# A change to a kernel

A Trainium2 kernel in raw Bass. Each change is traced through the code before it is run; then its result is given, and at the end why.

## The inputs

From the reference program:

~~~python
kernel_name = 'mk_decoder_postln_d4_seqx_r8_7cb74f'
~~~

The reference program's inputs, by name, type and shape:

~~~text
x: float32 [4, 256, 128]
ctx_768: float32 [4, 1601, 96]
mask_BxS2_bf1: bool [4, 1601]
L0_attn_WQ: float32 [128, 128]
L0_attn_WK: float32 [128, 128]
L0_attn_WV: float32 [128, 128]
L0_xattn_Wq: float32 [128, 128]
L0_xattn_Wk: float32 [96, 128]
L0_xattn_Wv: float32 [96, 128]
L0_xattn_Wo: float32 [128, 128]
L0_ffn_Ws1: float32 [128, 64]
L0_ffn_Ws2: float32 [64, 128]
L0_ffn_W1: float32 [8, 128, 64]
L0_ffn_W2: float32 [8, 64, 128]
L0_ffn_Wr: float32 [128, 8]
L1_attn_Wq: float32 [128, 128]
L1_attn_Wk: float32 [128, 128]
L1_attn_Wv: float32 [128, 128]
L1_attn_g_scale: float32 []
L1_xattn_Wq: float32 [128, 128]
L1_xattn_bq: float32 [128]
L1_xattn_Wk: float32 [96, 128]
L1_xattn_bk: float32 [128]
L1_xattn_Wv: float32 [96, 128]
L1_xattn_bv: float32 [128]
L1_ffn_router_prob: float32 [4, 256, 4]
L1_ffn_norm_w: float32 [128]
L1_ffn_norm_b: float32 [128]
L1_ffn_q_w: float32 [128, 128]
L1_ffn_q_b: float32 [128]
L1_ffn_k_w: float32 [128, 128]
L1_ffn_k_b: float32 [128]
L1_ffn_v_w: float32 [128, 128]
L1_ffn_v_b: float32 [128]
L1_ffn_o_w: float32 [128, 128]
L1_ffn_o_b: float32 [128]
L2_attn_Wq: float32 [128, 128]
L2_attn_Wk: float32 [128, 128]
L2_attn_Wv: float32 [128, 128]
L2_attn_Wo: float32 [128, 128]
L2_attn_bo: float32 [128]
L2_attn_gamma: float32 [128]
L2_attn_beta: float32 [128]
L2_xattn_Wq: float32 [128, 128]
L2_xattn_bq: float32 [128]
L2_xattn_Wk: float32 [96, 128]
L2_xattn_bk: float32 [128]
L2_xattn_Wv: float32 [96, 128]
L2_xattn_bv: float32 [128]
L2_xattn_W1: float32 [128, 256]
L2_xattn_b1: float32 [256]
L2_xattn_W2: float32 [256, 128]
L2_xattn_b2: float32 [128]
L2_ffn_gate_w: float32 [8, 128]
L2_ffn_gate_b: float32 [8]
L2_ffn_up_w: float32 [8, 408, 128]
L2_ffn_up_b: float32 [8, 408]
L2_ffn_gp_w: float32 [8, 408, 128]
L2_ffn_gp_b: float32 [8, 408]
L2_ffn_down_w: float32 [8, 128, 408]
L2_ffn_down_b: float32 [8, 128]
L3_attn_in_proj_w: float32 [4, 384, 128]
L3_attn_in_proj_b: float32 [4, 384]
L3_attn_out_proj_w: float32 [4, 128, 128]
L3_attn_out_proj_b: float32 [4, 128]
L3_attn_ffn1_w: float32 [4, 512, 128]
L3_attn_ffn1_b: float32 [4, 512]
L3_attn_ffn2_w: float32 [4, 128, 512]
L3_attn_ffn2_b: float32 [4, 128]
L3_attn_ln1_w: float32 [4, 128]
L3_attn_ln1_b: float32 [4, 128]
L3_attn_ln2_w: float32 [4, 128]
L3_attn_ln2_b: float32 [4, 128]
L3_attn_final_w: float32 [128]
L3_attn_final_b: float32 [128]
L3_xattn_Wq: float32 [128, 1024]
L3_xattn_Wk: float32 [96, 1024]
L3_xattn_Wv: float32 [96, 1024]
L3_xattn_Wo: float32 [1024, 128]
L3_xattn_bo: float32 [128]
L3_ffn_weight_q: int8 [128, 128]
L3_ffn_weight_scale: float32 [128]
L3_ffn_bias: float32 [128]
~~~

## The kernel

This version passes the check below. Parts that the changes do not touch are left out, as marked.

~~~python
from contextlib import ExitStack
import numpy as np
import concourse.bass as bass
from concourse import mybir
F32 = mybir.dt.float32
F32R = mybir.dt.float32r
BF16 = mybir.dt.bfloat16
I8 = mybir.dt.int8
U8 = mybir.dt.uint8
I32 = mybir.dt.int32
ALU = mybir.AluOpType
ACT = mybir.ActivationFunctionType
AX = mybir.AxisListType
NB, T, D = 4, 256, 128
NKEY, CD = 1601, 96
CR = CD + 2
NKT = 13
KPAIRS = 7
MW = 401
BIG = float(2.0 ** 100)
C8 = 8 ** -0.5
LN_EPS = 1e-5
CH = [0, 400, 800, 1199]
CHN = 402
KC, KW = [0, 400, 800, 1199], [400, 400, 399, 402]
KT0 = [128 * k for k in range(12)] + [NKEY - 128]
NLAYER = 17
FE, FT, NE = 408, 102, 8
L3A, L3T, L3X, L3F = 10, 14, 15, 16
CROSS = (1, 7)
SELF = (3, 5, 10, 11, 12, 13)
CAUSAL = (10, 11, 12, 13)
BEFORE_LAYER = {L: L - 1 for L in range(1, 17)}
BEFORE_LAYER.update({10: 9, 15: 13})
MAGIC = 12582912.0
def slots(d):
    return (32, 1) if d == 8 else (64, 1)
def layer_columns():
    lay = []
    def add(**kw):
        off, got = 0, {}
        for k, n in kw.items():
            got[k] = (off, n)
            off += n
        got["_n"] = off
        lay.append(got)
    add(q=128, k=128, v=128, band=512)
    add(q=512, k=128, v=128, o=128, qv=4, lo=2, tail=1, ts=1024, kb=1, tm=128, seln=128, seld=128)
    add(s1=64, w1=512, s2=128, w2=512, r=8, idx=16)
    add(q=512, k=512, wq=128, wk=128, v=128, qv=4, kv=4, lo=2, g=1, seln=128, seld=128)
    add(q=128, k=128, v=128, qb=1)
    add(q=512, k=512, v=128, o=128, qv=4, kv=4, lo=2, nw=1, nb=1, mt=256, mr=256, vb=128, ob=128, seln=128, seld=128)
    add(q=128, k=128, v=128, o=128, bo=128, ga=128, be=128)
    add(q=512, k=128, v=128, qv=4, lo=2, tail=1, ts=1024, kb=1, w1=256, b1=2, w2=256, b2=128, seln=128, seld=128)
    for _ in range(2):
        add(gp=NE // 2 * FE, up=NE // 2 * FE, dn=NE // 2 * 4 * 128, gb=16, ub=16, gw=8, gwb=8, idx=16)
    for _ in range(4):
        add(q=512, k=512, v=128, o=128, qv=4, kv=4, lo=2, f1=512, f2=512, f1b=4, l1w=1, l1b=1, l2w=1, l2b=1,
            vb=128, ob=128, f2b=128, qc=1024, kc=256, cma=256, cm2=128, fw=128, fb=128, seln=128, seld=128)
    add(qt=1024, kt=8 * CD)
    add(bo=128, ta=16 * CD, v=1024, o=2048, tail=1)
    add(ws=128, bi=128)
    return lay
LAY = layer_columns()
SLOT_COLS = [max(LAY[i]["_n"] for i in range(p, NLAYER, 2)) for p in range(2)]
SHARED = {kind: name for name, kinds in {
# ... lines 67 to 84 left out
def dma_place(kind, *key):
    if kind == "w":
        return (key[0] % 2,)
    if kind in ("ctx", "mask"):
        return (key[-1] % 2,)
    return () if kind == "stored" else key
class Dry:
    def matmul(self, *a, **k):
        return self
    def transpose(self, *a, **k):
        return self
    def activation(self, *a, **k):
        return self
    def copy(self, *a, **k):
        return self
    def tensor_copy(self, *a, **k):
        return self
    def tensor_scalar(self, *a, **k):
        return self
    def tensor_tensor(self, *a, **k):
        return self
    def scalar_tensor_tensor(self, *a, **k):
        return self
    def tensor_reduce(self, *a, **k):
        return self
    def tensor_tensor_reduce(self, *a, **k):
        return self
    def reciprocal(self, *a, **k):
        return self
    def bn_stats(self, *a, **k):
        return self
    def bn_aggr(self, *a, **k):
        return self
    def memset(self, *a, **k):
        return self
    def affine_select(self, *a, **k):
        return self
    def dma_start(self, *a, **k):
        return self
    def then_inc(self, *a):
        return self
class Signals:
    def __init__(self, order):
        self.order, self.sems, self.value, self.total = order, {}, {}, {}
        self.counting = True
class Lane:
    def __init__(self, name, eng, book):
        self.name, self.eng, self.book = name, eng, book
        self.made, self.at, self.known, self.latest = 0, -1, {}, None
    def steps(self):
        for i, (n, a) in enumerate(self.book.order):
            self.at = i
            yield n, a
    def sig(self, kind, *key):
        book, by = self.book, 16 if self.name == "sync" else 1
        self.made += 1
        self.latest = (kind, *key)
        if by == 16:
            kind = "_".join([kind, *map(str, dma_place(kind, *key))])
        kind = SHARED.get(kind, kind)
        if book.counting:
            owner, total = book.total.get(kind, (self.name, 0))
            assert owner == self.name and self.latest not in book.value, self.latest
            book.total[kind] = (owner, total + by)
            lane = kind if by == 16 else self.name
            book.value[self.latest] = (kind, total + by, lane, self.made, self.at)
            return None, by
        return book.sems[kind], by
    def tick(self):
        return self.sig(self.name + "_step", self.made)
    def wait_ge(self, kind, *key):
        book = self.book
        if book.counting:
            return
        name, value, lane, place, at = book.value[(kind, *key)]
        assert at <= self.at, (kind, key, book.order[self.at])
        if self.known.get(lane, 0) < place:
            self.known[lane] = place
            self.eng.wait_ge(book.sems[name], value)
class Plan:
    def __init__(self):
        self.order, self.chains, self.turn = [], {b: [] for b in range(NB)}, 0
    def go(self, n, *a):
        self.order.append((n, a))
    def pop(self, n=1):
        for _ in range(n):
            for _ in range(NB):
                c = self.chains[self.turn % NB]
                self.turn += 1
                if c:
                    self.order.append(c.pop(0))
                    break
    def flush(self, b):
        self.order += self.chains[b]
        self.chains[b] = []
    def drain(self):
        while any(self.chains.values()):
            self.pop()
def weights(p, L):
    if L < NLAYER:
        p.go("load", L)
def chain(L, b):
    ln = [("ln", (L, b, 0))]
    xt = [("xt", (L, b))]
# ... lines 189 to 207 left out
def before_heads(L, b):
    xt, vv = [("xt", (L, b))], [("vv", (L, b))]
    if L == 3:
        return xt + vv + [("rows3", (b,)), ("turn3", (b,))]
    return [("st", (L, b)), ("ln", (L, b, 0))] + xt + vv
# ... lines 213 to 224 left out
        c += [("ln", (L, b, 2)), ("aff13", (b,)), ("ln", (L, b, 3))]
    return c
def cross_layer(p, L):
    units = [(L, b, g) for b in range(NB) for g in range(4)]
    chunks = [(qt, j) for qt in range(2) for j in range(4)]
    def keys(b, j0, n):
        for j in range(j0, j0 + n):
            if b < NB:
                p.go("kp", L, b, j)
    def spread(i):
        for j in range(4):
            if i < 16:
                p.go("sp", *units[i], j)
    def queries(i):
        if i < 16:
            p.go("qp", *units[i])
    def values(b):
        for j in range(4):
            if b < NB:
                p.go("vx", L, b, j)
    def mask(b):
        if L == 1 and b < NB:
            p.go("mask", b)
    def most(i, h):
        if i < 16:
            p.go("mx", *units[i], h, *todo[h].pop(0))
    def weigh(i, k):
        if k >= 0:
            p.go("av", *units[i], k)
        elif k < -1 and i:
            _, b, g = units[i - 1]
            p.go("av", L, b, g, NKT + 1 + k)
            if k == -2:
                p.go("oc", L, b, g)
                if g == 3:
                    p.chains[b] += behind_heads(L, b)
    p.go("tables", L)
    p.go("ctx", L, 0)
    p.go("ctx", L, 1)
    p.go("xt", L, 0)
    mask(0)
    keys(0, 0, 4)
    for i in range(2):
        spread(i)
        queries(i)
    values(0)
    todo = [list(chunks), list(chunks)]
    for _ in range(8):
        most(0, 0)
        most(0, 1)
    p.go("mr", *units[0])
    p.go("mq", *units[0])
    for i, (_, b, g) in enumerate(units):
        todo = [list(chunks), list(chunks)]
        for half in range(14):
            k, own = half // 2, half % 2
            weigh(i, half - 3)
            most(i + 1, 1 - own)
            p.go("sc", L, b, g, k, 2 * own)
            p.go("sc", L, b, g, k, 2 * own + 1)
            if half in (4, 9):
                most(i + 1, own)
        p.pop()
        if g == 2:
            keys(b + 1, 2, 2)
        spread(i + 2)
        if i + 1 < 16:
            p.go("mr", *units[i + 1])
        queries(i + 2)
        if i + 1 < 16:
            p.go("mq", *units[i + 1])
        if g == 0:
            values(b + 1)
        if g == 1:
            if b + 1 < NB:
                p.go("xt", L, b + 1)
            mask(b + 1)
            keys(b + 1, 0, 2)
        if g == 3 and b + 2 < NB:
            p.go("ctx", L, b + 2)
    weigh(16, -3)
    weigh(16, -2)
def self_layers(p, layers):
    units = [(L, b, g) for L in layers for b in range(NB) for g in range(4)]
    n = len(units)
    def project(i):
        if i < n:
            L, b, g = units[i]
            if g == 0:
                p.flush(b)
                if b == 3 and L > L3A:
                    weights(p, L + 1)
            p.go("pj", L, b, g)
    def most(i, h):
        if i < n:
            L, b, g = units[i]
            if L == 5:
                if h == 0:
                    p.go("ms", L, b, g, 0)
                    p.go("ms", L, b, g, 1)
            elif L == 3:
                p.go("ms", L, b, g, 2 * h)
                p.go("ms", L, b, g, 2 * h + 1)
            else:
                for j in ((0,), (1, 2))[h]:
                    p.go("mc", L, b, g, j)
    def weigh(i, k):
        if i >= 0:
            p.go("as", *units[i], k)
# ... lines 334 to 369 left out
def last_cross(p):
    L = L3X
    units = [(b, q) for b in range(NB) for q in range(8)]
    def ready(i):
        b, q = units[i]
        if q == 0:
            p.flush(b)
            p.go("xt", L, b)
            p.go("split", b)
    def most(i, j):
        if i < 32:
            p.go("mx15", *units[i], j)
    def values(i, j):
        if i < 32:
            p.go("v15", *units[i], j)
# ... lines 385 to 496 left out
CU = [(L, b, g) for L in CROSS for b in range(NB) for g in range(4)]
SU = [(L, b, g) for L in SELF for b in range(NB) for g in range(4)]
XU = [(b, q) for b in range(NB) for q in range(8)]
X_TO_Z = [(5, 0), (13, 2)] + [(L, n) for L in CAUSAL for n in (0, 1)]
Z_TO_Z = [(6, 0)]
BANKS = {"sc": ("C", 1), "ss": ("S", 1), "sc15": ("S4", 1), "mx": ("D", 1), "mx15": ("M", 2), "av": ("A", 1), "as": ("A", 1),
         "av15": ("A", 1), "s4": ("S", 1)}
BANKS.update({n: ("M", 1) for n in (
    "xt", "xt2", "qk0", "v0", "s0", "t0", "av0", "vv", "pj", "ms", "mc", "ml", "ov", "on3", "out1",
    "w17", "out7", "r2", "h2", "g2", "out2", "rows3", "turn3", "q4", "k4", "v4", "s4b", "s4c", "t4", "av4", "q6", "k6", "v6", "t6", "c6",
    "a6", "out5", "out6", "gate", "ex", "down", "out10", "f1", "f2", "tab", "qp15", "mr15", "v15", "out15", "t16", "out16")})
FREED = {"xt": "xT", "xt2": "xT2", "qk0": "qk0_copied", "v0": "v0_copied", "s0": "scores0", "t0": "p0_copied", "kp": "keys_low", "sp": "keys", "qp": "q_rounded", "mx": "chunk_max", "mr": "q_max", "vx": "values", "vv": "values_self", "ms": "head_max",
         "mc": "head_max", "ml": "q_max_self", "ov": "heads_out", "on3": "sum_out", "out1": "sum_out", "out5": "sum_out",
         "out6": "sum_out", "out7": "sum_out", "out2": "sum_out", "out16": "sum_out", "av0": "sum_out", "out10": "x1",
         "w17": "hidden7", "r2": "logits2", "h2": "relu2", "g2": "gated2", "rows3": "rows3_copied", "turn3": "qk3", "q4": "q4_copied",
         "k4": "k4_copied", "v4": "v4_copied", "s4": "exp4", "s4b": "exp4", "s4c": "exp4", "t4": "p4_copied", "av4": "sum_out4",
         "q6": "exp_q6", "k6": "exp_k6", "v6": "v6_copied", "t6": "t6_copied", "c6": "c6_copied", "a6": "a6_copied",
         "gate": "exp_gate", "ex": "product", "down": "acc", "f1": "hidden", "f2": "x2", "tab": "table", "qp15": "q_split",
         "mx15": "chunk_max15", "mr15": "q_max15", "v15": "values15", "out15": "acc15", "t16": "q16_copied", "sc": "p", "ss": "p_self",
         "sc15": "p15"}
BANKS.update({n: ("E", 1) for n in ("kp", "sp", "qp", "mr", "vx")})
def banks(n, a):
    if n in ("xt", "ov") and a[0] in CROSS or n in ("out1", "w17", "out7"):
        return "E", 1
    return BANKS[n]
# ... lines 522 to 535 left out
def decoder(nc, A, out):
    order = make_order()
    book = Signals(order)
    with ExitStack() as ctx:
        def sb(name, cols, dt=F32, rows=128):
            return ctx.enter_context(nc.sbuf_tensor(name, [rows, cols], dt))
        def ps(name, cols):
            return ctx.enter_context(nc.psum_tensor(name, [128, cols], F32))
# ... lines 544 to 546 left out
        X = sb("X", NB * T)
# ... lines 548 to 552 left out
        xT_, z_, xb_, sm_ = [[sb(f"{n}{b}", c) for b in range(NB)] for n, c in (("xT", T), ("z", T), ("xb", T), ("sm", 192))]
# ... lines 554 to 557 left out
        P = sb("P", 4096)
        k_high, k_low = ks[3], sb("k_low", NKEY, F32R)
        qbd = [sb(f"qbd{i}", 1024, F32R) for i in range(3)]
        qbd5 = [ks[3][:, 512 * i:512 * i + 512] for i in range(2)]
        Mx5 = [ctxs[0][:, 256 * i:256 * i + 256] for i in range(2)]
        XO = ctxs[1][:, 0:NB * T]
        qsl = [qbd[0][:, T * i:T * i + T] for i in range(3)]
        tqs, hq = [sb(f"tqs{i}", 512) for i in range(2)], sb("hq", 1024, F32R)
        hqs = [hq[:, 512 * i:512 * i + 512] for i in range(2)]
        tqc, hqc = tqs[0][:, 0:T], qbd[1][:, 0:T]
        turn_k = [(qbd[2][:, 256 * g:256 * g + 128], qbd[2][:, 256 * g + 128:256 * g + 256]) for g in range(4)]
        turn_mask, mask_rows = hq[:, 804:932], [hq[:, 0:CHN], hq[:, CHN:2 * CHN], qbd[1][:, 512:512 + CHN], cmr[:, :]]
        part = [sb(f"part{i}", 32) for i in range(2)]
        Mx = [sb(f"Mx{i}", 256) for i in range(2)]
        O_ = [sb(f"O{i}", 1024) for i in range(2)]
        On_, rden_ = [sb(f"On{i}", T) for i in range(NB)], sb("rden", T)
        tmp = [sb(f"tmp{b}", 1792) for b in range(NB)]
        tiles = {"S": ((3, 4), (5, 6)), "M": ((0,), (1,), (2,)), "S4": ((3,), (4,), (5,), (6,)), "C": ((0,), (1,), (2,)),
                 "D": ((3, 4), (5, 6)), "E": ((3,), (4,), (5,), (6,)), "A": ((7,),)}
        tile_of, users_before, turn, user = {}, {}, dict.fromkeys(tiles, 0), {}
        def assign(n, a, pool, i, key):
            of = tiles[pool][turn[pool] % len(tiles[pool])]
            turn[pool] += 1
            tile_of[(n, *a, i)] = a_tile[:, :] if pool == "A" else bank_tile[:, 512 * of[0]:512 * of[-1] + 512]
            users_before[(n, *a, i)] = [user[k] for k in of if k in user]
            for k in of:
                user[k] = key
# ... lines 585 to 599 left out
        def W(L, name, rows=128):
            o, n = LAY[L][name]
            return wslot[L % 2][0:rows, o:o + n]
        def xrow(b):
            return X[:, b * T:(b + 1) * T]
        def v2(ap):
            return ap.rearrange("p (t d) -> p t d", t=2)
        def wide(ap):
            return ap.unsqueeze(1).to_broadcast([128, 2, 128])
        def cross_unit(L, b, g):
            c = CU.index((L, b, g))
            return c, ks[c % 3], qsl[c % 3]
        def self_unit(L, b, g):
            s = SU.index((L, b, g))
            return s, ks[s % 3], qbd5[s % 2] if L == 5 else qbd[s % 3]
        def heads_of(L):
            return (64, 2, 16) if L == 5 else (32, 4, 8)
        def v_cross(b):
            return Vb[b % 2][:, :].rearrange("p (k h e) -> p k h e", k=NKT, h=16)
        def v_self(L, b):
            if L == 5:
                return Vs[b][:, 0:272].rearrange("p (k h e) -> p k h e", k=2, h=8)
            return Vs[b][:, :].rearrange("p (k h e) -> p k h e", k=2, h=16)
        def p_cross(c, k, r):
            i = (4 * (KPAIRS * c + k) + r) % 8
            return P[:, 512 * i:512 * i + 512]
        def p_self(s, k):
            i = (2 * s + k) % 4
            return P[:, 1024 * i:1024 * i + 1024]
        def p_last(v, k):
            i = (13 * v + k) % 8
            return P[:, 512 * i:512 * i + 512]
        def last_keys(b):
            return ks[2 * (b % 2)], ks[2 * (b % 2) + 1]
        def total15(v):
            return tmp[1 + v % 2][:, 1024:1536]
        def o15(v):
            return tmp[3 * (v % 2)][:, 1024:1280]
        def expert_tiles(e, b):
            i = (4 * e + b) % 2
            return tmp[i][:, 0:1024].rearrange("p (k n) -> p k n", k=4), tmp[2 + i][:, 0:1024].rearrange("p (k n) -> p k n", k=4)
        def weights4(b):
            return tmp[(b + 2) % 4][:, 0:1664]
        def tensor(T_):
            pe = T_.eng
            def bank(n, *a, i=0):
                for done in users_before[(n, *a, i)]:
                    T_.wait_ge(*done)
                return tile_of[(n, *a, i)]
            def rows_out(m, lhs, rhs):
                for i in range(2):
                    for k in range(len(lhs)):
                        last = pe.matmul(m[:, 128 * i:128 * i + 128], lhs[k][:, 128 * i:128 * i + 128], rhs[k], start=(k == 0),
                                         stop=(k == len(lhs) - 1))
                return last
            def source(L, b):
                T_.wait_ge("w", L)
                T_.wait_ge("xT_masked" if L == 5 else "xT", L, b)
                return xT_[b][:, :]
            for n, a in T_.steps():
# ... lines 660 to 663 left out
                elif n in ("xt", "xt2"):
# ... lines 665 to 667 left out
                    if normed:
                        T_.wait_ge("norm", L, b, 0 if n == "xt" else 1)
                    elif L:
                        T_.wait_ge("x", BEFORE_LAYER[L], b)
# ... lines 672 to 682 left out
                elif n == "s0":
                    b, = a
                    T_.wait_ge("qk0_copied", b)
                    m = bank(n, b)
                    pe.matmul(m[:, 0:256], tmp[b][:, 0:128], tmp[b][:, 256:512], start=True, stop=True)
# ... lines 688 to 698 left out
                elif n == "av0":
                    b, = a
                    T_.wait_ge("p0_copied", b)
                    T_.wait_ge("v0_copied", b)
                    rows_out(bank(n, b), [tmp[b][:, 0:256], tmp[b][:, 256:512]],
# ... lines 704 to 1086 left out
                elif n == "mx15":
                    b, q, j = a
                    T_.wait_ge("keys15", b)
                    T_.wait_ge("q_high", b, q)
                    qq, kh = qbd[XU.index((b, q)) % 3], last_keys(b)[0]
                    for i in range(2):
# ... lines 1093 to 1113 left out
                elif n == "sc15":
# ... lines 1115 to 1120 left out
                    pe.matmul(m, kh[0:CD, s0:s0 + 128], qq[0:CD, 512:1024], start=False, stop=False)
                    pe.matmul(m, kl[0:CD, s0:s0 + 128], qq[0:CD, 0:512], start=False, stop=True).then_inc(*T_.sig("sc15_mm", *a))
                elif n == "av15":
                    b, q, k = a
# ... lines 1125 to 1155 left out
        def scalar(S):
            act = S.eng
            for n, a in S.steps():
                if n in ("xt", "xt2"):
# ... lines 1160 to 1163 left out
                    if L == 5 or L in CAUSAL:
                        S.wait_ge("w", L)
                        sc, bi = ("nw", "nb") if L == 5 else ("l1w", "l1b") if n == "xt" else ("l2w", "l2b")
                        act.activation(xT_[b][:, :], m[:, 0:T], ACT.Identity, bias=W(L, bi), scale=W(L, sc)).then_inc(
                            *S.sig(done, *a))
                    else:
                        act.copy(xT_[b][:, :], m[:, 0:T]).then_inc(*S.sig(done, *a))
                elif n == "qk0":
                    S.wait_ge("qk0_mm", *a)
                    act.copy(tmp[a[0]][:, 0:512], tile_of[(n, *a, 0)]).then_inc(*S.sig("qk0_copied", *a))
                elif n == "v0":
                    S.wait_ge("v0_mm", *a)
                    act.copy(tmp[a[0]][:, 512:768], tile_of[(n, *a, 0)][:, 0:256]).then_inc(*S.sig("v0_copied", *a))
                elif n == "s0":
                    b, = a
# ... lines 1179 to 1183 left out
                elif n == "t0":
                    S.wait_ge("t0_mm", *a)
                    act.copy(tmp[a[0]][:, 0:512], tile_of[(n, *a, 0)]).then_inc(*S.sig("p0_copied", *a))
                elif n == "kp":
                    L, b, j = a
# ... lines 1189 to 1192 left out
                elif n == "sp":
                    L, b, g, j = a
                    c, kk, _ = cross_unit(L, b, g)
                    S.wait_ge("w", L)
                    S.wait_ge("sp_mm", *a)
                    if c >= 3:
                        S.wait_ge("sc_mm", *CU[c - 3], KPAIRS - 1, 3)
                    act.activation(kk[:, KC[j]:KC[j] + KW[j]], tile_of[(n, *a, 0)][:, 0:KW[j]], ACT.Identity, bias=W(L, "kb")).then_inc(
                        *S.sig("keys", *a))
                elif n == "qp":
                    L, b, g = a
                    c = CU.index(a)
                    col, m = W(L, "qv")[:, g:g + 1], tile_of[(n, *a, 0)]
                    S.wait_ge("w", L)
                    S.wait_ge("qp_mm", *a)
                    if c:
                        S.wait_ge("q_slots", *CU[c - 1])
                    act.activation(hqc, m[:, 0:T], ACT.Identity, bias=col)
                    act.activation(tqc, m[:, 0:T], ACT.Identity, bias=col).then_inc(*S.sig("q_rounded", *a))
                elif n == "sc":
                    L, b, g, k, r = a
                    c, w = CU.index((L, b, g)), 256 if k == KPAIRS - 1 else 512
                    S.wait_ge("sc_mm", *a)
                    i = KPAIRS * c + k - 2
                    if i >= 0:
                        S.wait_ge("av_mm", *CU[i // KPAIRS], min(2 * (i % KPAIRS) + 1, NKT - 1))
                    act.activation(p_cross(c, k, r)[:, 0:w], tile_of[(n, *a, 0)][:, 0:w], ACT.Exp, scale=C8).then_inc(
                        *S.sig("p", *a))
                elif n == "vx":
# ... lines 1222 to 1228 left out
                    if j == 3:
                        S.wait_ge("w", L)
                        act.activation(dst, src, ACT.Identity, scale=W(L, "tail")).then_inc(*S.sig("values", *a))
                    else:
                        act.activation(dst, src, ACT.Copy, scale=1.0).then_inc(*S.sig("values", *a))
                elif n == "oc":
                    L, b, g = a
# ... lines 1236 to 1239 left out
                elif n == "w17":
# ... lines 1241 to 1243 left out
                    act.activation(tmp[b][:, 0:256], m[:, 0:256], ACT.Relu, bias=W(7, "b1")[:, 0:1])
                    act.activation(tmp[b][:, 256:512], m[:, 256:512], ACT.Relu, bias=W(7, "b1")[:, 1:2]).then_inc(
                        *S.sig("hidden7", b))
                elif n == "prob2":
# ... lines 1248 to 1265 left out
                elif n == "vv":
# ... lines 1267 to 1271 left out
                    act.activation(v_self(L, b)[:, :, :, 0:d],
                                   tile_of[(n, *a, 0)][:, 0:256].rearrange("p (k h e) -> p k h e", k=2, h=H),
                                   ACT.Copy, scale=1.0).then_inc(*S.sig("values_self", *a))
                elif n == "pj":
                    L, b, g = a
# ... lines 1277 to 1314 left out
                elif n == "ss":
# ... lines 1316 to 1321 left out
                    if L in CAUSAL and k == 1:
                        p4 = p_self(s, 1).rearrange("p (r n) -> p r n", r=4)
                        act.activation(p4[:, :, 128:256], m.rearrange("p (r n) -> p r n", r=4)[:, :, 128:256], ACT.Exp,
                                       scale=C8).then_inc(*S.sig("p_self", *a))
                    else:
                        c = 1.0 if L == 3 else float(128 ** -0.5) if L == 5 else C8
                        act.activation(p_self(s, k), m, ACT.Exp, scale=c).then_inc(*S.sig("p_self", *a))
                elif n == "f1":
                    L, b, j = a
# ... lines 1331 to 1337 left out
                elif n == "q4":
                    b, = a
                    S.wait_ge("w", 4)
                    S.wait_ge("q4_mm", b)
                    act.activation(O_[b % 2][:, 0:256], tile_of[(n, b, 0)][:, 0:T], ACT.Identity, bias=W(4, "qb")).then_inc(
                        *S.sig("q4_copied", b))
                elif n == "k4":
# ... lines 1345 to 1443 left out
                elif n == "qp15":
                    v = XU.index(a)
                    S.wait_ge("qp15_mm", *a)
                    if v >= 3:
                        S.wait_ge("sc15_mm", *XU[v - 3], NKT - 1)
                    act.copy(qbd[v % 3][0:CD, 0:512], tile_of[(n, *a, 0)][0:CD, :]).then_inc(*S.sig("q_high", *a))
                elif n == "mr15":
                    v = XU.index(a)
                    S.wait_ge("mr15_mm", *a)
                    act.copy(qbd[v % 3][CD:CD + 1, 0:512], tile_of[(n, *a, 0)][CD:CD + 1, :]).then_inc(*S.sig("q_max15", *a))
                elif n == "v15":
                    b, q, j = a
# ... lines 1456 to 1460 left out
                    if j == 3:
                        act.activation(dst, src, ACT.Identity, scale=W(L3X, "tail")).then_inc(*S.sig("values15", *a))
                    else:
                        act.copy(dst, src).then_inc(*S.sig("values15", *a))
                elif n == "sc15":
# ... lines 1466 to 1469 left out
                    if i >= 0:
# ... lines 1471 to 1473 left out
                        else:
                            S.wait_ge("sum15", *XU[i // 13], max(1, i % 13))
                    act.activation(p_last(v, k), tile_of[(n, *a, 0)], ACT.Exp, scale=0.125).then_inc(*S.sig("p15", *a))
                elif n == "oc15":
                    v = XU.index(a)
# ... lines 1479 to 1487 left out
        def vector(V):
            dve = V.eng
            def own():
                V.wait_ge(*V.latest)
            def moments(src, b, *key):
                st, mv = sm_[b][:, 0:12], sm_[b][:, 12:16]
                own()
                dve.bn_stats(st[:, 0:6], v2(src)[:, 0, :])
                dve.bn_stats(st[:, 6:12], v2(src)[:, 1, :]).then_inc(*V.tick())
                own()
                dve.bn_aggr(mv[:, 0:2], st[:, 0:6])
                dve.bn_aggr(mv[:, 2:4], st[:, 6:12]).then_inc(*V.sig("moments", *key))
            def pairs_out(b, m, cols, done):
                for i in range(2):
                    last = dve.scalar_tensor_tensor(v2(z_[b][:, :])[:, i, :], m[:, 128 * i:128 * i + 128], cols[:, i:i + 1],
                                                    v2(xrow(b))[:, i, :], ALU.mult, ALU.add)
                last.then_inc(*done)
            def residual(n, L, b, base):
                V.wait_ge("sum_mm", L, b)
                dve.tensor_tensor(z_[b][:, :], tile_of[(n, b, 0)][:, 0:T], base, ALU.add).then_inc(*V.sig("sum_out", n, b))
                moments(z_[b][:, :], b, L, b, 0)
            for n, a in V.steps():
# ... lines 1510 to 1517 left out
                elif n == "ln":
# ... lines 1519 to 1524 left out
                    dve.tensor_scalar(dst[:, 0, :], src[:, 0, :], mv[:, 0:1], rs[:, 0:1], ALU.subtract, ALU.mult)
                    dve.tensor_scalar(dst[:, 1, :], src[:, 1, :], mv[:, 2:3], rs[:, 1:2], ALU.subtract, ALU.mult).then_inc(
                        *(V.sig("norm", L, b, i) if to_z else V.sig("x", L, b)))
                elif n == "xt":
                    L, b = a
                    if L == 5:
                        V.wait_ge("w", L)
                        V.wait_ge("xT", L, b)
                        dve.tensor_tensor(xT_[b][:, :], xT_[b][:, :], W(5, "mt"), ALU.mult).then_inc(*V.sig("xT_masked", L, b))
                elif n == "s0":
# ... lines 1535 to 1538 left out
                    dve.scalar_tensor_tensor(sc, tile_of[(n, b, 0)], float(1.0 / np.sqrt(np.float32(128))), W(0, "band"), ALU.mult,
                                             ALU.mult).then_inc(*V.sig("scores0", b))
                    own()
                    dve.tensor_reduce(sm_[b][:, 20:22], v2(sc), AX.X, ALU.max, negate=True).then_inc(*V.sig("max0", b))
# ... lines 1543 to 1551 left out
                elif n == "tables":
                    L, = a
# ... lines 1554 to 1560 left out
                        last = dve.tensor_copy(turn_mask, W(L, "tm"))
                    last.then_inc(*V.sig("tables", L))
                elif n == "mask":
                    b, = a
                    V.wait_ge("mask", b)
                    if b:
                        V.wait_ge("sp_mm", 1, b - 1, 3, 3)
                    for j in range(4):
                        last = dve.tensor_scalar(mask_rows[j][0:1, :], tmp[b][0:1, 0:MW].bitcast(U8)[:, CH[j]:CH[j] + CHN], -1.0, BIG,
                                                 ALU.add, ALU.mult)
                    last.then_inc(*V.sig("mask_row", b))
                elif n == "kp":
                    L, b, j = a
                    V.wait_ge("keys_high", *a)
                    if b:
                        V.wait_ge("sp_mm", L, b - 1, 3, 3)
                    dve.scalar_tensor_tensor(k_low[:, KC[j]:KC[j] + KW[j]], k_high[:, KC[j]:KC[j] + KW[j]].bitcast(F32), -1.0,
                                             tile_of[(n, *a, 0)][:, 0:KW[j]], ALU.mult, ALU.add).then_inc(*V.sig("keys_low", *a))
                elif n == "qp":
                    L, b, g = a
                    c, kk, qq = cross_unit(*a)
                    V.wait_ge("q_rounded", *a)
                    if c >= 3:
                        V.wait_ge("sc_mm", *CU[c - 3], KPAIRS - 1, 3)
                    dve.scalar_tensor_tensor(qq[:, :], hqc.bitcast(F32), W(L, "lo")[:, 0:1], tqc, ALU.mult, ALU.add).then_inc(
                        *V.sig("q_slots", *a))
                elif n == "mx":
                    L, b, g, h, qt, j = a
                    c = CU.index((L, b, g))
                    at = 16 * h + 4 * qt + j
                    V.wait_ge("mx_mm", *a)
                    dve.tensor_reduce(part[c % 2][:, at:at + 9:8].unsqueeze(2),
                                      tile_of[(n, *a, 0)].rearrange("p (i n) -> p i n", i=2)[:, :, 0:CHN], AX.X, ALU.max).then_inc(
                        *V.sig("chunk_max", *a))
                elif n == "mq":
                    c, kk, qq = cross_unit(*a)
                    V.wait_ge("mr_mm", *a)
                    dve.tensor_tensor(qq[:, :], tile_of[("mr", *a, 0)][:, 0:T], qq[:, :].bitcast(F32), ALU.add).then_inc(
                        *V.sig("q_max", *a))
                elif n == "mr":
# ... lines 1601 to 1603 left out
                    if c >= 2:
                        V.wait_ge("mr_mm", *CU[c - 2])
                    dve.tensor_reduce(Mx[c % 2][:, :].rearrange("p (t c) -> p t c", t=2)[:, :, 0:128:32].rearrange("p t r -> p r t"),
                                      part[c % 2][:, 0:32].rearrange("p (r t c) -> p r t c", r=4, t=2), AX.X, ALU.max,
# ... lines 1608 to 1632 left out
                elif n == "top":
# ... lines 1634 to 1638 left out
                    def bc(q):
                        return q.unsqueeze(2).to_broadcast([128, 2, 8])
# ... lines 1641 to 1663 left out
                    if L == 2:
                        own()
                        dve.tensor_tensor(s[:, 162:164], vv2, v1, ALU.subtract).then_inc(*V.sig("gap2", b))
                elif n == "prob2":
                    b, = a
                    s = sm_[b]
                    dv, r1, r2, o1, o2 = s[:, 162:164], s[:, 164:166], s[:, 166:168], s[:, 30:46], s[:, 46:62]
                    def bc8(q):
                        return q.unsqueeze(2).to_broadcast([128, 2, 8])
# ... lines 1673 to 1736 left out
                        dve.scalar_tensor_tensor(t[:, 256:512], m[:, 256:512], W(L, "qv")[:, g:g + 1],
                                                 W(L, "qc")[:, 256 * g:256 * g + 256], ALU.add, ALU.add).then_inc(
                            *V.sig("kq_sums", *a))
# ... lines 1740 to 1747 left out
                    dve.scalar_tensor_tensor(kk[:, 0:T], h[:, 0:256], W(L, "lo")[:, 1:2], t[:, 0:256], ALU.mult, ALU.add).then_inc(
                        *V.sig("k_self", *a))
                    dve.scalar_tensor_tensor(t[:, 256:512], h[:, 256:512], W(L, "lo")[:, 0:1], t[:, 256:512], ALU.mult,
                                             ALU.add).then_inc(*V.sig("q_low_self", *a))
# ... lines 1752 to 1778 left out
                    dve.tensor_reduce(mt, m3, AX.X, ALU.max, negate=True).then_inc(*V.sig("head_max", *a))
# ... lines 1780 to 1795 left out
                    dve.tensor_tensor(z, z, W(5, "mr"), ALU.mult).then_inc(*V.tick())
# ... lines 1797 to 1909 left out
                    def bc8b(q):
                        return q.unsqueeze(2).to_broadcast([128, 2, 8])
# ... lines 1912 to 1976 left out
                        dve.scalar_tensor_tensor(total15(v), p_last(v, k), W(L3X, "tail"), total15(v), ALU.mult, ALU.add).then_inc(
                            *V.sig("sums15", b, q))
# ... lines 1979 to 2025 left out
        def gpsimd(G):
            pool = G.eng
            def base(b, bias, *done):
                pool.tensor_tensor(v2(xb_[b][:, :]), v2(xrow(b)), wide(bias), ALU.add).then_inc(*done)
            for n, a in G.steps():
# ... lines 2031 to 2038 left out
                elif n == "ones":
                    L, = a
# ... lines 2041 to 2047 left out
                elif n == "q_zeros":
                    L, = a
# ... lines 2050 to 2054 left out
                elif n == "ones_self":
                    L, = a
# ... lines 2057 to 2120 left out
        def sync(Y):
            sp = Y.eng
            for n, a in Y.steps():
                if n == "start":
                    sp.dma_start(cst[:, :], A["cst"]).then_inc(*Y.sig("cst"))
                    for b in range(NB):
                        sp.dma_start(v2(xrow(b)), A["x"][b].rearrange("(t p) d -> p t d", p=128)).then_inc(*Y.sig("x_in", b))
                    sp.dma_start(wqi[:, :], A["wq8"]).then_inc(*Y.sig("wq8"))
                elif n == "load":
                    L, = a
# ... lines 2131 to 2139 left out
                    w = LAY[L]["_n"]
                    sp.dma_start(wslot[L % 2][:, 0:w], A[f"w{L}"]).then_inc(*Y.sig("w", L))
                elif n == "ctx":
                    L, b = a
# ... lines 2144 to 2153 left out
                    elif L == 7:
                        Y.wait_ge("v4_mm", b + 2, 3)
                    elif L == 15:
                        Y.wait_ge("x", 7, b + 2)
                        for i in range(NB if b else 0):
                            Y.wait_ge("x", 13, i)
                    sp.dma_start(ctxs[b % 2][0:CR, :], A["ctx"][b]).then_inc(*Y.sig("ctx", L, b))
                    if L == 1:
                        Y.wait_ge("x", 0, b)
                        sp.dma_start(tmp[b][0:1, 0:MW].bitcast(I32), A["mask"][b:b + 1, :]).then_inc(*Y.sig("mask", b))
                elif n == "store":
                    b, = a
                    Y.wait_ge("x", 16, b)
                    sp.dma_start(out[b].rearrange("(t p) d -> p t d", p=128), v2(xrow(b))).then_inc(*Y.sig("stored", b))
            Y.wait_ge("stored", NB - 1)
        for name, program in (("tensor", tensor), ("scalar", scalar), ("vector", vector), ("gpsimd", gpsimd), ("sync", sync)):
            program(Lane(name, Dry(), book))
        book.counting = False
        for kind in book.total:
            book.sems[kind] = ctx.enter_context(nc.semaphore("s_" + kind))
        block = ctx.enter_context(nc.Block())
        @block.tensor
        def _(eng):
            tensor(Lane("tensor", eng, book))
        @block.scalar
        def _(eng):
            scalar(Lane("scalar", eng, book))
        @block.vector
        def _(eng):
            vector(Lane("vector", eng, book))
        @block.gpsimd
        def _(eng):
            gpsimd(Lane("gpsimd", eng, book))
        @block.sync
        def _(eng):
            sync(Lane("sync", eng, book))
def pack_inputs(I):
    f = np.float32
    I = {k: np.asarray(v) for k, v in I.items()}
    A = {}
# ... lines 2194 to 2198 left out
    mask = np.zeros((NB, 4 * MW), np.uint8)
# ... lines 2200 to 2207 left out
    def put(L, name, a, rows=None):
        o, n = LAY[L][name]
        a = np.asarray(a)
        Ws[L][0:a.shape[0], o:o + a.shape[1]] = a
    def spread(w, d, which):
        R, _ = slots(d)
        G = 128 // R
        o = np.zeros((w.shape[0], 512), f)
        for h in range(128 // d):
            c = (h // G) * 128 + (h % G) * R + 1
            for s in range(3):
                o[:, c + s * d:c + s * d + d] = w[:, h * d:h * d + d]
        return o
    def blocks(d, rows, value=1.0):
        R, _ = slots(d)
        o = np.zeros((1, 512), f)
        for h in range(512 // R):
            for r in rows:
                o[0, h * R + r] = value
        return o
    def vec(row):
        return np.ascontiguousarray(row.reshape(4, 128).T)
    def lows(d, alibi=False):
        R, _ = slots(d)
        o = np.zeros((128, 2), f)
        for h in range(128 // R):
            o[h * R + 1 + d:h * R + 1 + 2 * d, 0] = -1.0
            o[h * R + 1 + 2 * d:h * R + 1 + 3 * d, 1] = -1.0
            if alibi:
                o[h * R + 26, 0] = o[h * R + 28, 0] = -1.0
        return o
    def selectors(L, d):
        H = 128 // d
        n = np.zeros((128, 128), f)
        e = np.zeros((128, 128), f)
        for h in range(H):
            r = h % 4
            for i in range(d):
                n[32 * r + i, h * d + i] = 1.0
                e[32 * r + d, h * d + i] = 1.0
        put(L, "seln", n)
        put(L, "seld", e)
    def ctxw(w, bias=None):
        o = np.zeros((CR, w.shape[1]), f)
        o[0:CD] = w
        if bias is not None:
            o[CD + 1] = bias
        return o
    def wide(v):
        return np.broadcast_to(v[None, :], (128, v.shape[0]))
    tail = np.ones((128, 1), f)
# ... lines 2259 to 2264 left out
    put(0, "band", keep.reshape(2, 128, T).transpose(1, 0, 2).reshape(128, 512))
    def cross(L, p, bq=None, bk=None, bv=None, mask=False):
        put(L, "q", spread(I[p + "Wq"], 8, 0))
        put(L, "k", ctxw(I[p + "Wk"], bk))
        put(L, "v", ctxw(I[p + "Wv"], bv))
        row = np.zeros((1, 512), f) if bq is None else spread(bq[None, :], 8, 0)
        if mask:
            row = row + blocks(8, [31])
        put(L, "qv", vec(row))
        put(L, "lo", lows(8))
        put(L, "tail", tail)
        ts = np.zeros((128, 4, 2, 128), f)
        for h in range(16):
            for i in range(8):
                for at in range(3):
                    ts[8 * h + i, h // 4, at // 2, 32 * (h % 4) + 1 + 8 * at + i] = 1.0
        put(L, "ts", ts.reshape(128, 1024))
        kb = np.zeros((128, 1), f)
        kb[0::32] = 1.0
# ... lines 2284 to 2296 left out
    idx = np.broadcast_to(np.tile(np.arange(8, 0, -1).astype(f), 2)[None, :], (128, 16))
# ... lines 2298 to 2343 left out
        L, e = 8 + k, slice(4 * k, 4 * k + 4)
# ... lines 2345 to 2370 left out
    for l in range(4):
        L = L3A + l
# ... lines 2373 to 2396 left out
    def paired(w):
        return w.reshape(8, 128, w.shape[1]).transpose(1, 0, 2).reshape(128, 8 * w.shape[1])
# ... lines 2399 to 2412 left out
def kernel(**inputs):
# ... lines 2414 to 2418 left out
    for name, a in packed.items():
        a = np.ascontiguousarray(a)
        arrays[f"in_{name}"] = a
        args[name] = nc.dram_tensor(f"in_{name}", a.shape, mybir.dt.from_np(a.dtype), kind="ExternalInput").ap()
    out = nc.dram_tensor("out_x", (NB, T, D), F32, kind="ExternalOutput").ap()
# ... lines 2424 to 2427 left out
~~~

## The check

Each version is built for the chip and then run in the instruction-level simulator with its race detector on. The run must end, and the outputs must be finite and agree with the reference within bounds. A version can fail by a data race, a semaphore race, a deadlock, NaN or inf, wrong values, a read of memory that it has not written, or a refusal by the build. The simulator fills memory that was never written with NaN and refuses most reads of bytes that still belong to an earlier tile.

## Change 1, to the kernel above

~~~diff
--- before.py
+++ after.py
@@ -45,13 +45,13 @@
         got["_n"] = off
         lay.append(got)
     add(q=128, k=128, v=128, band=512)
-    add(q=512, k=128, v=128, o=128, qv=4, lo=2, tail=1, ts=1024, kb=1, tm=128, seln=128, seld=128)
+    add(q=512, k=128, v=128, o=128, qv=4, qm=1, qvm=4, tail=1, ts=1024, kb=1, tm=128, seln=128, seld=128)
     add(s1=64, w1=512, s2=128, w2=512, r=8, idx=16)
     add(q=512, k=512, wq=128, wk=128, v=128, qv=4, kv=4, lo=2, g=1, seln=128, seld=128)
     add(q=128, k=128, v=128, qb=1)
     add(q=512, k=512, v=128, o=128, qv=4, kv=4, lo=2, nw=1, nb=1, mt=256, mr=256, vb=128, ob=128, seln=128, seld=128)
     add(q=128, k=128, v=128, o=128, bo=128, ga=128, be=128)
-    add(q=512, k=128, v=128, qv=4, lo=2, tail=1, ts=1024, kb=1, w1=256, b1=2, w2=256, b2=128, seln=128, seld=128)
+    add(q=512, k=128, v=128, qv=4, qm=1, qvm=4, tail=1, ts=1024, kb=1, w1=256, b1=2, w2=256, b2=128, seln=128, seld=128)
     for _ in range(2):
         add(gp=NE // 2 * FE, up=NE // 2 * FE, dn=NE // 2 * 4 * 128, gb=16, ub=16, gw=8, gwb=8, idx=16)
     for _ in range(4):
@@ -231,15 +231,14 @@
         for j in range(j0, j0 + n):
             if b < NB:
                 p.go("kp", L, b, j)
-    def spread(i):
-        for j in range(4):
-            if i < 16:
-                p.go("sp", *units[i], j)
-    def queries(i):
+    def spread(i, j):
         if i < 16:
-            p.go("qp", *units[i])
-    def values(b):
-        for j in range(4):
+            p.go("sp", *units[i], j)
+    def queries(i, n):
+        if i < 16:
+            p.go(n, *units[i])
+    def values(b, j0, n):
+        for j in range(j0, j0 + n):
             if b < NB:
                 p.go("vx", L, b, j)
     def mask(b):
@@ -265,9 +264,11 @@
     mask(0)
     keys(0, 0, 4)
     for i in range(2):
-        spread(i)
-        queries(i)
-    values(0)
+        for j in range(4):
+            spread(i, j)
+        queries(i, "qp")
+        queries(i, "qs")
+    values(0, 0, 4)
     todo = [list(chunks), list(chunks)]
     for _ in range(8):
         most(0, 0)
@@ -279,27 +280,37 @@
         for half in range(14):
             k, own = half // 2, half % 2
             weigh(i, half - 3)
-            most(i + 1, 1 - own)
+            if half == 10:
+                queries(i + 2, "qs")
+            if half < 12:
+                most(i + 1, 1 - own)
             p.go("sc", L, b, g, k, 2 * own)
             p.go("sc", L, b, g, k, 2 * own + 1)
-            if half in (4, 9):
+            if half in (1, 3, 6, 8):
                 most(i + 1, own)
-        p.pop()
-        if g == 2:
-            keys(b + 1, 2, 2)
-        spread(i + 2)
-        if i + 1 < 16:
-            p.go("mr", *units[i + 1])
-        queries(i + 2)
-        if i + 1 < 16:
-            p.go("mq", *units[i + 1])
-        if g == 0:
-            values(b + 1)
-        if g == 1:
-            if b + 1 < NB:
-                p.go("xt", L, b + 1)
-            mask(b + 1)
-            keys(b + 1, 0, 2)
+            if half == 4:
+                if g == 1 and b + 1 < NB:
+                    p.go("xt", L, b + 1)
+                if g == 2:
+                    keys(b + 1, 2, 2)
+                    mask(b + 1)
+                if g == 0:
+                    values(b + 1, 0, 2)
+                spread(i + 2, 0)
+                spread(i + 2, 1)
+            if half == 7:
+                p.pop()
+            if half == 9:
+                spread(i + 2, 2)
+                spread(i + 2, 3)
+                queries(i + 2, "qp")
+                if g == 0:
+                    values(b + 1, 2, 2)
+                if g == 1:
+                    keys(b + 1, 0, 2)
+            if half == 12 and i + 1 < 16:
+                p.go("mr", *units[i + 1])
+                p.go("mq", *units[i + 1])
         if g == 3 and b + 2 < NB:
             p.go("ctx", L, b + 2)
     weigh(16, -3)
@@ -505,7 +516,7 @@
     "xt", "xt2", "qk0", "v0", "s0", "t0", "av0", "vv", "pj", "ms", "mc", "ml", "ov", "on3", "out1",
     "w17", "out7", "r2", "h2", "g2", "out2", "rows3", "turn3", "q4", "k4", "v4", "s4b", "s4c", "t4", "av4", "q6", "k6", "v6", "t6", "c6",
     "a6", "out5", "out6", "gate", "ex", "down", "out10", "f1", "f2", "tab", "qp15", "mr15", "v15", "out15", "t16", "out16")})
-FREED = {"xt": "xT", "xt2": "xT2", "qk0": "qk0_copied", "v0": "v0_copied", "s0": "scores0", "t0": "p0_copied", "kp": "keys_low", "sp": "keys", "qp": "q_rounded", "mx": "chunk_max", "mr": "q_max", "vx": "values", "vv": "values_self", "ms": "head_max",
+FREED = {"xt": "xT", "xt2": "xT2", "qk0": "qk0_copied", "v0": "v0_copied", "s0": "scores0", "t0": "p0_copied", "kp": "keys_low", "sp": "keys", "qp": "q_slots", "mx": "chunk_max", "mr": "q_max", "vx": "values", "vv": "values_self", "ms": "head_max",
          "mc": "head_max", "ml": "q_max_self", "ov": "heads_out", "on3": "sum_out", "out1": "sum_out", "out5": "sum_out",
          "out6": "sum_out", "out7": "sum_out", "out2": "sum_out", "out16": "sum_out", "av0": "sum_out", "out10": "x1",
          "w17": "hidden7", "r2": "logits2", "h2": "relu2", "g2": "gated2", "rows3": "rows3_copied", "turn3": "qk3", "q4": "q4_copied",
@@ -564,7 +575,7 @@
         qsl = [qbd[0][:, T * i:T * i + T] for i in range(3)]
         tqs, hq = [sb(f"tqs{i}", 512) for i in range(2)], sb("hq", 1024, F32R)
         hqs = [hq[:, 512 * i:512 * i + 512] for i in range(2)]
-        tqc, hqc = tqs[0][:, 0:T], qbd[1][:, 0:T]
+        q_high = [qbd[1][:, T * i:T * i + T] for i in range(2)]
         turn_k = [(qbd[2][:, 256 * g:256 * g + 128], qbd[2][:, 256 * g + 128:256 * g + 256]) for g in range(4)]
         turn_mask, mask_rows = hq[:, 804:932], [hq[:, 0:CHN], hq[:, CHN:2 * CHN], qbd[1][:, 512:512 + CHN], cmr[:, :]]
         part = [sb(f"part{i}", 32) for i in range(2)]
@@ -1202,13 +1213,12 @@
                 elif n == "qp":
                     L, b, g = a
                     c = CU.index(a)
-                    col, m = W(L, "qv")[:, g:g + 1], tile_of[(n, *a, 0)]
                     S.wait_ge("w", L)
                     S.wait_ge("qp_mm", *a)
-                    if c:
-                        S.wait_ge("q_slots", *CU[c - 1])
-                    act.activation(hqc, m[:, 0:T], ACT.Identity, bias=col)
-                    act.activation(tqc, m[:, 0:T], ACT.Identity, bias=col).then_inc(*S.sig("q_rounded", *a))
+                    if c >= 2:
+                        S.wait_ge("q_slots", *CU[c - 2])
+                    act.activation(q_high[c % 2], tile_of[(n, *a, 0)][:, 0:T], ACT.Identity, bias=W(L, "qvm")[:, g:g + 1],
+                                   scale=W(L, "qm")).then_inc(*S.sig("q_rounded", *a))
                 elif n == "sc":
                     L, b, g, k, r = a
                     c, w = CU.index((L, b, g)), 256 if k == KPAIRS - 1 else 512
@@ -1576,14 +1586,15 @@
                         V.wait_ge("sp_mm", L, b - 1, 3, 3)
                     dve.scalar_tensor_tensor(k_low[:, KC[j]:KC[j] + KW[j]], k_high[:, KC[j]:KC[j] + KW[j]].bitcast(F32), -1.0,
                                              tile_of[(n, *a, 0)][:, 0:KW[j]], ALU.mult, ALU.add).then_inc(*V.sig("keys_low", *a))
-                elif n == "qp":
+                elif n == "qs":
                     L, b, g = a
                     c, kk, qq = cross_unit(*a)
+                    V.wait_ge("w", L)
                     V.wait_ge("q_rounded", *a)
                     if c >= 3:
                         V.wait_ge("sc_mm", *CU[c - 3], KPAIRS - 1, 3)
-                    dve.scalar_tensor_tensor(qq[:, :], hqc.bitcast(F32), W(L, "lo")[:, 0:1], tqc, ALU.mult, ALU.add).then_inc(
-                        *V.sig("q_slots", *a))
+                    dve.scalar_tensor_tensor(qq[:, :], tile_of[("qp", *a, 0)][:, 0:T], W(L, "qv")[:, g:g + 1],
+                                             q_high[c % 2].bitcast(F32), ALU.add, ALU.subtract).then_inc(*V.sig("q_slots", *a))
                 elif n == "mx":
                     L, b, g, h, qt, j = a
                     c = CU.index((L, b, g))
@@ -2271,7 +2282,11 @@
         if mask:
             row = row + blocks(8, [31])
         put(L, "qv", vec(row))
-        put(L, "lo", lows(8))
+        qm = np.zeros((128, 1), f)
+        for r in range(0, 128, 32):
+            qm[r + 9:r + 17] = 1.0
+        put(L, "qm", qm)
+        put(L, "qvm", qm * vec(row))
         put(L, "tail", tail)
         ts = np.zeros((128, 4, 2, 128), f)
         for h in range(16):
~~~

### Trace

1. The diff in order.
 - `layer_columns`: `lo=2` becomes `qm=1, qvm=4` in layers 1 and 7.
 - `cross_layer`: `spread`, `queries`, `values` go piecewise. A new step `qs` splits off `qp`. `most` is re-timed, and `xt`, `keys`, `mask`, `values`, `sp`, `qp`, `qs`, `pop`, `mr`, `mq` move inside the half loop.
 - `FREED["qp"]`: `q_rounded` becomes `q_slots`.
 - Buffers: `tqc` (tqs[0]) and `hqc` give way to `q_high[0..1]` = qbd[1] columns 0:256 and 256:512.
 - Scalar `qp`: one activation with bias `qvm` and scale `qm`, waiting on `q_slots` of c-2.
 - Vector `qs`: reads the PSUM tile, `qv` and `q_high`, writes `qq`.
 - Packing: `qm` and `qvm` put for both cross layers.

2. Columns. Layer 1 grows by 3 to 512+384+4+1+4+1+1024+1+128+256 = 2315. Layer 7 becomes 2701. Both use odd slots, whose maximum comes from layers 11 and 13 (over 5000 columns), so SBUF does not grow. `ts` moves from offset 903 to 906, still a multiple of 4 bytes.

3. Are `qm` and `qvm` written in full and is the value the same? `vec(row)` is [128,4], `qm` is [128,1], and the product is [128,4]; both `put` calls fill 128 rows. `spread` puts three copies of q at slot rows 1-8, 9-16 and 17-24. The old `lows(8)` column 0 holds -1 on rows 9-16. `qm[r + 9:r + 17] = 1.0` selects the same rows for r = 0, 32, 64, 96. Old: `qq` = tq - round(q) on those rows, q elsewhere. New: q_high = round(m·1 + qv) there and 0 elsewhere, and `qq` = (m + qv) - q_high. Row 31, the mask row, has qm 0 and keeps qv = 1. The values agree.

4. Operand rules. `qs` has one PSUM tensor, one SBUF tensor and a [128,1] SBUF scalar. The Trainium skill's PSUM page allows a VectorE instruction at most one PSUM tensor input, and there is one. Both SBUF inputs start at partition 0. The activation takes per-partition scale and bias, as its ScalarE page allows.

5. Does `q_high` overlap another live buffer? `mask_rows[2]` is qbd[1] from 512 to 914, while q_high ends at 512. `qsl` is qbd[0] 0:768, `turn_k` is qbd[2], and the other mask rows are in `hq` and `cmr`. No overlap inside the layer. Layer 3 uses qbd[1] between the cross layers: its PE readers precede `qp_mm` of c = 16, and scalar waits for `qp_mm`. The gpsimd `q_zeros` lines are left out.

6. Is q_high reused safely? c = 0 and 1 write slots 0 and 1 without a wait. c = 2 has `S.wait_ge("q_slots", *CU[c - 2])`, so slot 0 waits for `qs` of c = 0. c = 17 waits for c = 15 and c = 31 for c = 29. `qs` waits for `q_rounded`, a signal on the activation that wrote it. Closed.

7. Can the PSUM tile of `qp` be overwritten before `qs` reads it? `users_before` now carries `("q_slots", ...)`, so the next PE user waits for the vector read. The scalar read precedes it by `q_rounded`, so the two readers never collide.

8. Can that wait point forward, tripping the `at <= self.at` assertion? Within unit i, half 9 ends sp 2, sp 3, qp, then two vx (g = 0) or two kp (g = 1). Half 10 starts with an `av` (bank 7), then `qs`, and only then `most`. Pool E has four tiles, and at most two E turns follow qp before qs. The D tiles, over the same banks 3-6, take no turn in that gap: half 9's `most` precedes, since the extras are at 1, 3, 6 and 8. The `pop` is at half 7. In the prologue `qp` and `qs` are adjacent. So it stays an earlier step.

9. Are all 16 maxima issued? Halves 0 to 11 give h = 1 six times (even) and h = 0 six times (odd). The extras at 1 and 3 have own = 1, at 6 and 8 own = 0: two each. That is 8 and 8, neither short nor an empty `pop(0)`. `mr` at half 12 follows the last of them, at half 11. Some of its vector wait lines are left out; the last chunk is h = 0, as before the change.

10. Moved spreads. At unit i, `sp` of c = i+2 writes ks[(i+2)%3], which unit i-1 used. `S.wait_ge("sc_mm", *CU[c - 3], KPAIRS - 1, 3)` names unit i-1's last score, already issued. Scores of unit i and maxima of i+1 use the other two slots. `qs` waits the same for `qsl`.

11. Moved keys. At g = 1, half 9, sp chunks 2 and 3 of (b,3) come first, then kp 0 and 1 of b+1. The vector wait `sp_mm, L, b - 1, 3, 3`, taken with b+1, names (b,3,3), issued just before. kp 2 and 3 come at g = 2, half 4, ahead of spread of (b+1,0). All four chunks exist before sp 0 starts.

12. Moved mask. At g = 2, half 4, it comes before `spread(i + 2, 0)`, the first user of b+1's row. Its wait `sp_mm, 1, b - 1, 3, 3` with b+1 names (b,3,3), from the preceding unit. The row DMA was queued with `ctx`.

13. Moved values. At g = 0 of b, half 4, vx of b+1 writes Vb[(b+1)%2], last read by `av` 12 of (b-1,3). `weigh` at half 1 gives k = -2, NKT+1-2 = 12, so that read is issued three halves earlier. The scalar wait lines are left out, but any wait on it points back.

14. `xt` of b+1 now precedes unit i's pop. It waits on `("x", L-1, b+1)`; whether that is drained before the layer lies in `make_order`, left out. `qp` of (b+1,0) comes one unit later, after xt.

15. Score side: `q_slots` of c = i+1 comes in unit i-1 half 10, before its first `mx` in unit i half 0. `mq` follows `mr` at half 12, after every `mx`, and before unit i+1's `sc`. `mq` waits `mr_mm`, which follows the mx matmuls on PE, whose matmuls complete in order by the Trainium skill's TensorE page.

16. Forecast. Every new wait names an earlier step, so no cycle appears, and no unordered access was found. The riskiest new access is the vector read of qp's PSUM tile a half after the scalar read; `"qp": "q_slots"` in FREED closes it. Residual doubt lies in unseen waits and the earlier `xt`. A pass is expected.

Verdict before the run: it passes the check (chance of passing: 85 in 100).

### Result

The version failed with a semaphore race.

~~~text
SemaphoreRace: DVE (I-23223) waits for semaphore $228 s_mask_1 >= 16, which can be met by SP (I-31432) (incremented it to 16) and also by SP (I-31439) (incremented it to 32): on hardware the wait may pass after either.
~~~

## Trying a fix

The message says that DVE's wait for s_mask_1 >= 16 can be met by SP's increment to 16 or to 32. `dma_place` takes the batch modulo 2, so the row DMAs of batches 1 and 3 share s_mask_1, and the wait is that of `mask` for batch 1. The change moved `mask(b + 1)` from g == 1, ahead of all four key chunks, to g == 2, behind the last two. Batch 3's row DMA follows `("ctx", 1, 3)`, whose left-out waits likely name readers of batch 1's context; these no longer follow the mask wait. A printed wait on `x` of layer 0 does not either. The repair must order the second increment after the first wait. `mask_row` of b - 2 does so directly, keeps the new schedule and depends on no bank turn.

~~~diff
--- before.py
+++ after.py
@@ -2172,4 +2172,6 @@
                     if L == 1:
                         Y.wait_ge("x", 0, b)
+                        if b >= 2:
+                            Y.wait_ge("mask_row", b - 2)
                         sp.dma_start(tmp[b][0:1, 0:MW].bitcast(I32), A["mask"][b:b + 1, :]).then_inc(*Y.sig("mask", b))
                 elif n == "store":
~~~

`mask_row` of batch 1 is signalled by DVE after its wait on s_mask_1, so SP cannot start the row DMA of batch 3 before that wait has passed. Batch 2 is ordered behind batch 0 likewise. Both signals come from steps before the `ctx` step that waits, so the `at` assertion holds and no cycle arises. No semaphore or buffer is added. What remains is a second fault in left-out waits that this message hid. Chance of passing: 80 in 100.

The patched version passed the check.

The patch cures the fault: DVE's `mask_row` signal follows its wait on the row DMA, and the run passes, though the patched version was not run on a chip. The guess at the left-out `ctx` waits stays untested. The repair need not order the second increment after the wait, as the try says it must: order after the increments that the wait counts would also do. What is given up is SP's freedom to issue the row DMA, and what it queues after it, before `mask_row` of b - 2. A separate semaphore per mask in `dma_place` would be another place to mend.

## Why change 1 failed

A wait must not be meetable by a later increment that is ordered neither after the wait nor after the increments it counts. The message names the wait and the later increment that can meet it.

Before the change, DVE's wait preceded `keys_low` of chunk 0, which PE awaits before reusing that bank, ahead of chunks 2 and 3. That SP awaits one of these readers before batch 3's row DMA is inferred, since those waits are left out. After the change all four chunks come ahead of the mask wait, so that chain no longer holds.

The Trainium skill's DMA page says two in-flight DMAs on one semaphore can pass a wait before the first has landed, so a chip could read a stale `tmp[1]` row.

The trace in hindsight. Step 12 went wrong. Of the waits it tested only `sp_mm` and closed with "The row DMA was queued with `ctx`", as if that let DVE's wait on the DMA move freely. What orders the next DMA on the same semaphore was left unasked. Step 16's "no unordered access was found" does not cover this either: a later increment of a shared semaphore that could meet a wait which does not count it has to be ordered as well as the bytes.

Step 2 also errs: layers 11 and 13 have 4882 columns, not over 5000. The odd maximum is layer 9, with 1632+1632+2048+64 = 5376, so its conclusion stands.

To carry over. When a step that waits on a shared semaphore is moved, check that each later increment that could meet the wait is still ordered after the wait or after the increments it counts, perhaps through a chain the old position supplied.
